# A change to a kernel

A Trainium2 kernel in raw Bass. Each change is traced through the code before it is run; then its result is given, and at the end why.

## The inputs

From the reference program:

~~~python
kernel_name = 'mk_cond_seq_d2_seqx_r2_87fb6e'
~~~

The reference program's inputs, by name, type and shape:

~~~text
x: float32 [8, 512, 512]
cond_2048: float32 [8, 1024]
mask_BxSx1_fk1: float32 [8, 512, 1]
mask_BxS_ik0: int32 [8, 512]
L0_cond_ln_w: float32 [512]
L0_cond_ln_b: float32 [512]
L0_cond_Wq: float32 [512, 512]
L0_cond_bq: float32 [512]
L0_cond_Wk: float32 [512, 512]
L0_cond_bk: float32 [512]
L0_cond_Wv: float32 [512, 512]
L0_cond_bv: float32 [512]
L0_cond_W_emb: float32 [1024, 1024]
L0_cond_b_emb: float32 [1024]
L0_cond_ln2_w: float32 [512]
L0_cond_ln2_b: float32 [512]
L0_cond_W_out: float32 [512, 512]
L0_cond_b_out: float32 [512]
L1_cond_norm_scale: float32 [512]
L1_cond_norm_bias: float32 [512]
L1_cond_Wq: float32 [512, 512]
L1_cond_bq: float32 [512]
L1_cond_Wk: float32 [512, 512]
L1_cond_bk: float32 [512]
L1_cond_Wv: float32 [512, 512]
L1_cond_bv: float32 [512]
L1_cond_film_emb_W: float32 [1024, 1024]
L1_cond_film_emb_b: float32 [1024]
L1_cond_film_norm_scale: float32 [512]
L1_cond_film_norm_bias: float32 [512]
L1_cond_film_out_W: float32 [512, 512]
L1_cond_film_out_b: float32 [512]
~~~

## The kernel

This version passes the check below. Parts that the changes do not touch are left out, as marked.

~~~python
from contextlib import ExitStack
import concourse.bass as bass
from concourse import mybir
P = 128
LAYERS = 2
B, S, D, E = 8, 512, 512, 1024
T = S // P
C = D // P
KE = E // P
UNITS = LAYERS * B
HEADS = (8, 16)
# ... lines 12 to 23 stand in the diff
ALU = mybir.AluOpType
ACT = mybir.ActivationFunctionType
AX_X = mybir.AxisListType.X
# ... lines 27 to 32 stand in the diff
assert len(SLOTS) % RING == 0
def order(u):
# ... lines 35 to 54 left out
        before, n = order(now)[place]
        if slot(before, n) == slot(name, i):
            return before.rstrip("'"), n, now + OFFSET[before.rstrip("'")] - (before == "O'")
def build(nc, x_d, emb_d, mask0_d, mask1_d, maskcol0_d, maskcol1_d, w_d, bias_d, wemb_d, cols_d, ident_d, blocks_d, out_d):
    with ExitStack() as ctx:
        def sb(name, shape, dt):
            return ctx.enter_context(nc.sbuf_tensor("sb_" + name, shape, dt))
        def sem(name):
            return ctx.enter_context(nc.semaphore(name))
        x = sb("x", [P, B * T, D], F32)
        w_hi = [sb(f"w_hi{i}", [P, C, D], F16) for i in range(5)]
        w_lo = [sb(f"w_lo{i}", [P, C, D], F16) for i in range(5)]
        w_stage = sb("w_stage", [P, C, D], F32)
        xh_or_h = sb("xh_or_h", [P, T, D], F32)
# ... lines 69 to 72 left out
        xt_hi = sb("xt_hi", [P, C, S], F16)
        xt_lo = sb("xt_lo", [P, C, S], F16)
        ht_hi = sb("ht_hi", [P, C, S], F16)
        ht_lo = sb("ht_lo", [P, C, S], F16)
        att = sb("att", [P, C, P], F32)
        tanh = sb("tanh", [P, 2, S], F32)
        mask_raw = sb("mask_raw", [P, S], F32)
        mask_add = sb("mask_add", [P, S], F32)
# ... lines 81 to 90 stand in the diff
        film_now = sb("film_now", [P, 4, C], F32)
        mask_cols = sb("mask_cols", [P, LAYERS, B, T], F32)
        mask_int = sb("mask_int", [P, B, T], I32)
        mask_now = sb("mask_now", [P, T], F32)
        emb = sb("emb", [P, KE, B], F32)
        emb_half = sb("emb_half", [P, KE, B], F32)
        emb_tanh = sb("emb_tanh", [P, KE, B], F32)
        film_f = sb("film_f", [P, 2 * C, B], F32)
        film_g = sb("film_g", [P, C, B], F32)
        film_s = sb("film_s", [P, C, B], F32)
        peak = sb("peak", [P, LAYERS, 8], F32)
        peak_all = sb("peak_all", [P, LAYERS, 8], F32)
        scale_up = sb("scale_up", [P, LAYERS, 8], F32)
# ... lines 104 to 112 stand in the diff
        k_shift = sb("k_shift", [P, C], F32)
        k_sum = sb("k_sum", [P, C], F32)
# ... lines 115 to 118 left out
        minus_half = sb("minus_half", [P, T], F32)
        x_stats = sb("x_stats", [P, T, 6], F32)
# ... lines 121 to 127 stand in the diff
        y_var = sb("y_var", [P, T], F32)
        y_rstd = sb("y_rstd", [P, T], F32)
        y_add = sb("y_add", [P, T], F32)
# ... lines 131 to 137 stand in the diff
            return x[:, bass.ds(b * T, T), :] if not isinstance(b, int) else x[:, b * T:b * T + T, :]
        def xt(b, t):
            return x[:, bass.ds(b * T + t, 1), :].squeeze(1) if not isinstance(b, int) else x[:, b * T + t, :]
        def batch(unit, layer):
            return unit - layer * B
        last_ht_hi, last_ht_lo = xt_hi, xt_lo
# ... lines 144 to 165 stand in the diff
        q_max_ready, q_centred, q_exp, q_summed, q_recip_ready = (
            sem("q_max_ready"), sem("q_centred"), sem("q_exp"), sem("q_summed"), sem("q_recip_ready"))
        x_stats_ready, x_mv_ready, x_var_ready, x_rstd_ready, x_affine_ready = (
# ... lines 169 to 179 stand in the diff
        @block.sync
        def _(sp):
            def load_mask(layer, b):
                src = (mask0_d, mask1_d)[layer]
                row = src[b:b + 1, :] if isinstance(b, int) else src[bass.ds(b, 1), :]
                dst = mask_raw[:] if layer == 0 else mask_raw[:].bitcast(I32)
                sp.dma_start(dst, row.broadcast_to([P, S])).then_inc(mask_loaded, 16)
# ... lines 187 to 208 stand in the diff
                    sp.wait_ge(mask_ready, u + 1)
                    load_mask(following, batch(u + 1, following))
                if back == 1:
                    sp.wait_ge(x_new, 4 * u)
                    store(batch(u - 1, 1))
# ... lines 214 to 216 left out
            def load_x(b, loaded):
                sp.dma_start(xu(b), x_d[b].rearrange("(t p) d -> p t d", p=P)).then_inc(loaded, 16)
# ... lines 219 to 224 left out
            sp.dma_start(mask_int[:], maskcol1_d).then_inc(cols_loaded, 16)
            sp.dma_start(emb[:], emb_d).then_inc(cols_loaded, 16)
            load_w(0, V_)
            load_mask(0, 0)
            load_w(0, Q_)
# ... lines 230 to 248 stand in the diff
            for t in range(T):
                sp.wait_ge(x_new, 4 * (UNITS - 1) + t + 1)
                sp.dma_start(out_d[B - 1, t * P:t * P + P, :], xt(B - 1, t)).then_inc(out_stored, 16)
            sp.wait_ge(out_stored, 16 * (B - 1 + T))
        @block.tensor
        def _(pe):
            def take_bank(name, i, u):
                before = previous_user(name, i, u)
                if before is not None:
                    stage, n, unit = before
                    pe.wait_ge(FREES[stage], 4 * unit + n + 1)
                return bank(name, i)
            def product(out, pairs):
                for n, (lhs, rhs) in enumerate(pairs):
                    last = nc.tensor.matmul(out, lhs, rhs, start=(n == 0), stop=(n == len(pairs) - 1))
# ... lines 264 to 283 stand in the diff
                    last = nc.tensor.transpose(out[:, j * P:j * P + P], source(i, j), ident[:])
                last.then_inc(done[name], 1)
            def turn_x(u):
                for i in range(C):
# ... lines 288 to 317 stand in the diff
                    pe.wait_ge(q_exp, 4 * u + i + 1)
                    turn("QT", i, u, lambda t, c: q[:, t, c * P:c * P + P])
                pe.wait_ge(att_ready, u + 1)
                for t in range(T):
                    pe.wait_ge(qt_ready, 4 * u + t + 1)
                    out = take_bank("Y", t, u)
                    for c in range(C):
# ... lines 325 to 347 stand in the diff
                    pe.wait_ge(k_normed, 4 * (batch(u, 1) + 1))
                for i in range(T):
# ... lines 350 to 358 stand in the diff
                    pe.wait_ge(att_ready, u)
                for c in range(C):
                    f = slice(c * P, c * P + P)
                    left, right = (kt_or_y, v) if front == 0 else (v, kt_or_y)
                    last = product(att_ps[:, c, :], [(left[:, t, f], right[:, t, f]) for t in range(T)])
                last.then_inc(att_summed, 1)
                if following is not None:
# ... lines 366 to 376 stand in the diff
                banks = [take_bank("YT", i, u) for i in range(C)]
                for t in range(T):
                    pe.wait_ge(yh_ready, 4 * (u - 1) + t + 1)
# ... lines 380 to 386 left out
                for c in range(C):
                    pe.wait_ge(ht_lo_ready, 4 * (u - 1) + c + 1)
                    for i in range(T):
# ... lines 390 to 392 left out
                        last = nc.tensor.matmul(banks[i], last_ht_lo[:, c, s], hi[:, c, :], start=False, stop=(c == C - 1))
# ... lines 394 to 410 stand in the diff
            step(UNITS - 1, 1, 1, None)
            last_step(UNITS, 1)
        @block.vector
        def _(dve):
            links = [0]
            def link(ins):
                links[0] += 1
                ins.then_inc(dve_chain, 1)
                dve.wait_ge(dve_chain, links[0])
# ... lines 420 to 422 left out
            def power(layer, n):
# ... lines 424 to 466 stand in the diff
                link(nc.vector.tensor_scalar(film_f[:, 0:C, :], film_f[:, 0:C, :], 1.0, None, ALU.add))
                link(nc.vector.tensor_tensor(film_g[:], film_f[:, 0:C, :], wide(LN2_W), ALU.mult))
                link(nc.vector.tensor_tensor(film_s[:], film_f[:, 0:C, :], wide(LN2_B), ALU.mult))
                link(nc.vector.tensor_tensor(film_s[:], film_s[:], film_f[:, C:2 * C, :], ALU.add))
                link(nc.vector.tensor_reduce(peak[:, layer, 4:5], film_g[:].rearrange("p c b -> p (c b)"), AX_X, ALU.max,
                                             apply_absolute_value=True))
# ... lines 473 to 489 left out
            def x_statistics(unit, layer):
# ... lines 491 to 495 left out
                wait_here(x_stats_ready, 4 * (unit + 1), 4)
                for t in range(T):
                    nc.vector.bn_aggr(x_mean_var[:, t, :], x_stats[:, t, :]).then_inc(x_mv_ready, 1)
                dve.wait_ge(x_mv_ready, 4 * (unit + 1))
# ... lines 500 to 512 stand in the diff
                    dve.wait_ge(x_biased, unit + 1)
                    b = batch(unit, back)
                    for t in tiles:
                        dve.wait_ge(done["O"], 4 * unit + t + 1)
                        nc.vector.scalar_tensor_tensor(out=xt(b, t), in0=bank("O", t), scalar=down_o[:, back:back + 1],
                                                       in1=xt(b, t), op0=ALU.mult, op1=ALU.add).then_inc(x_new, 1)
                if back is not None:
                    dve.wait_ge(y_rstd_ready, u)
                    nc.vector.scalar_tensor_tensor(out=y_add[:], in0=y_mean_var[:, :, 0], scalar=-1.0, in1=y_rstd[:],
                                                   op0=ALU.mult, op1=ALU.mult).then_inc(y_affine_ready, 1)
# ... lines 523 to 528 stand in the diff
                    if front == 0:
                        nc.vector.tensor_scalar(mask_add[:], mask_raw[:], 1.0, mask_scale[:], ALU.subtract, ALU.mult
# ... lines 531 to 538 left out
                    for i in range(C):
                        wait_here(done["K"], 4 * u + i + 1, i)
# ... lines 541 to 560 stand in the diff
                    dve.wait_ge(k_exp, 4 * (u + 1))
# ... lines 562 to 567 left out
                if back is not None:
                    for c in range(C):
                        dve.wait_ge(film_read, 4 * (u - 1) + c + 1)
                        nc.vector.scalar_tensor_tensor(out=xh_or_h[:, c, :], in0=tanh[:, c % 2, :], scalar=1.0,
# ... lines 572 to 596 stand in the diff
                    by_head = lambda a: a.rearrange("p (h e) -> p h e", h=heads)
                    wide = lambda a: a.unsqueeze(2).broadcast_to([P, heads, D // heads])
                    for t in range(T):
                        dve.wait_ge(done["Q"], 4 * u + t + 1)
                        nc.vector.scalar_tensor_tensor(out=q[:, t, :], in0=bank("Q", t), scalar=scale_down[:, front, Q_:Q_ + 1],
                                                       in1=bias_q[front][:], op0=ALU.mult, op1=ALU.add).then_inc(q_biased, 1)
                        dve.wait_ge(q_biased, 4 * u + t + 1)
                        nc.vector.tensor_reduce(q_max[:, t, 0:heads], by_head(q[:, t, :]), AX_X, ALU.max).then_inc(q_max_ready, 1)
# ... lines 605 to 612 stand in the diff
                    if front == 0:
                        for c in range(C):
                            last = nc.vector.scalar_tensor_tensor(out=att[:, c, :], in0=att_ps[:, c, :],
                                                                  scalar=k_recip[:, c:c + 1], in1=blocks[:, 0, :],
                                                                  op0=ALU.mult, op1=ALU.mult)
# ... lines 618 to 627 stand in the diff
                        nc.vector.tensor_reduce(q_sum[:, t, 0:heads], by_head(q[:, t, :]), AX_X, ALU.add).then_inc(q_summed, 1)
                    dve.wait_ge(q_summed, 4 * (u + 1))
# ... lines 630 to 636 left out
                if front is not None:
# ... lines 638 to 649 left out
                    dve.wait_ge(y_mv_ready, 4 * (u + 1))
# ... lines 651 to 689 stand in the diff
            with dve.Fori(B + 1, UNITS - 1) as u:
                step(u, 1, 1, 1)
# ... lines 692 to 694 left out
        def _(act):
            def split_high(layer, m):
                act.wait_ge(w_scale_ready, 4 * layer + m + 1)
                if layer == 1 and m != K_:
# ... lines 699 to 717 stand in the diff
                    nc.scalar.copy((ht_hi if front is not None else last_ht_hi)[:, c, :], xh_or_h[:, c, :]).then_inc(ht_hi_ready, 1)
                if back is not None:
# ... lines 720 to 730 left out
                if back is not None:
                    act.wait_ge(film_now_ready, u)
                    for c in range(C):
# ... lines 734 to 736 left out
                        nc.scalar.activation(tanh[:, c % 2, :], bank("YT", c), ACT.Tanh, bias=film_now[:, 1, c:c + 1],
                                             scale=film_now[:, 0, c:c + 1])
                        nc.scalar.activation(xh_or_h[:, c, :], bank("YT", c), ACT.Identity, bias=film_now[:, 3, c:c + 1],
                                             scale=film_now[:, 2, c:c + 1]).then_inc(film_read, 1)
                        if c and front is None:
# ... lines 742 to 749 stand in the diff
                        act.wait_ge(done["KT"], 4 * u + t + 1)
                        nc.scalar.activation(kt_or_y[:, t, :], bank("KT", t), ACT.Copy, scale=mask_now[:, t:t + 1]
                                             ).then_inc(kt_ready, 1)
                if following is not None:
                    normalise_x(u + 1, following, u if back is not None else None)
                if front is not None:
                    for t in range(T):
# ... lines 757 to 767 stand in the diff
                        nc.scalar.copy(k_or_qt[:, t, :], bank("QT", t)).then_inc(qt_ready, 1)
                if prep == 1:
                    split_high(1, Q_)
# ... lines 771 to 784 stand in the diff
                step(u, 1, 1, 1)
# ... lines 786 to 788 left out
        def _(pool):
# ... lines 790 to 795 stand in the diff
                nc.gpsimd.tensor_tensor(xu(b), xu(b), bias_o[layer][:].unsqueeze(1).broadcast_to([P, T, D]), ALU.add
                                        ).then_inc(x_biased, 1)
# ... lines 798 to 803 stand in the diff
            def step(u, front, back, following, prep=None):
# ... lines 805 to 812 stand in the diff
                    hi, lo = (ht_hi, ht_lo) if front is not None else (last_ht_hi, last_ht_lo)
                    for c in range(C):
# ... lines 815 to 836 stand in the diff
            pool.wait_ge(row_bias_loaded[1], 48)
# ... lines 838 to 882 left out
~~~

## The check

Each version is built for the chip and then run in the instruction-level simulator with its race detector on. The run must end, and the outputs must be finite and agree with the reference within bounds. A version can fail by a data race, a semaphore race, a deadlock, NaN or inf, wrong values, a read of memory that it has not written, or a refusal by the build. The simulator fills memory that was never written with NaN and refuses most reads of bytes that still belong to an earlier tile. The race detector takes semaphore waits and drains, with what follows from them, as order. Queue order serves between TensorE's matmuls and transposes, except in the row-tile case below; on another engine it does not order a compute instruction's write after an earlier compute instruction's read, whatever the distance. It also counts as data races, when nothing orders them, two engines on one PSUM bank and 32-partition quadrant, reads included; two matmuls from different row tiles of one tiling mode into one bank and quadrant; and two Pool instructions in which different Q7 cores both read or both write the same 16 partitions, the cores being counted from each operand's start partition. A wait on an engine's compute instruction covers its earlier compute instructions. Most reads of SBUF or PSUM bytes last written under another tensor's name are refused, padding included.

## Change 1, to the kernel above

~~~diff
--- before.py
+++ after.py
@@ -12,12 +12,11 @@
 EPS = 1e-5
 RING = 6
 UP = 2.0**13
-X_SCALE = 2.0**11
 NORM_MAX = float(D) ** 0.5 * 1.001
 MASK_ADD = 1e6
 MASKED_OUT = -3e38
 EXP_BITS = 0x7F800000
-TINY = 2.0**-60
+TINY = 2.0**-38
 F32 = mybir.dt.float32
 F16 = mybir.dt.float16
 I32 = mybir.dt.int32
@@ -27,6 +26,7 @@
 RMAX = bass.bass_isa.ReduceOp.max
 LN_W, LN_B, B_K, LN2_W, LN2_B, B_EMB = 0, 4, 8, 12, 16, 20
 COLS = 28
+LN = 7
 STAGES = [("K", 0), ("YT", -1), ("V", 0), ("KT", 0), ("Q", 0), ("XT", 1), ("O", -1), ("QT", 0), ("Y", 0)]
 OFFSET = dict(STAGES)
 SLOTS = [(name, i) for name, _ in STAGES for i in range(4)]
@@ -81,10 +81,9 @@
         bias_q = [sb(f"bias_q{i}", [P, D], F32) for i in range(LAYERS)]
         bias_v = [sb(f"bias_v{i}", [P, D], F32) for i in range(LAYERS)]
         bias_o = [sb(f"bias_o{i}", [P, D], F32) for i in range(LAYERS)]
-        bias_k = sb("bias_k", [P, LAYERS, C], F32)
         wemb = sb("wemb", [P, 2, KE, P], F32)
         cols = sb("cols", [P, LAYERS, COLS], F32)
-        lnb_wide = sb("lnb_wide", [P, C, P], F32)
+        ln_now = sb("ln_now", [P, LAYERS, 2, C], F32)
         ident = sb("ident", [P, P], F32)
         blocks = sb("blocks", [P, LAYERS, P], F32)
         film = [sb(f"film{i}", [P, B, 4, C], F32) for i in range(LAYERS)]
@@ -104,9 +103,6 @@
         scale_down = sb("scale_down", [P, LAYERS, 8], F32)
         down_o = sb("down_o", [P, LAYERS], F32)
         mask_scale = sb("mask_scale", [P, 1], F32)
-        row_peak = sb("row_peak", [P, C], F32)
-        w_scale = sb("w_scale", [P, C], F32)
-        ones = sb("ones", [P, C], F32)
         warm = sb("warm", [P, 1], F32)
         k_max = sb("k_max", [P, C], F32)
         k_top = sb("k_top", [P, C], F32)
@@ -121,7 +117,6 @@
         x_mean_var = sb("x_mean_var", [P, T, 2], F32)
         x_var = sb("x_var", [P, T], F32)
         x_rstd = sb("x_rstd", [P, T], F32)
-        x_mul = sb("x_mul", [P, T], F32)
         x_add = sb("x_add", [P, T], F32)
         y_stats = sb("y_stats", [P, T, 6], F32)
         y_mean_var = sb("y_mean_var", [P, T, 2], F32)
@@ -131,7 +126,7 @@
         spare = sb("spare", [P, 6], F32)
         ring = [ctx.enter_context(nc.psum_tensor(f"ring{i}", [P, 512], F32)) for i in range(RING)]
         att_ps = ctx.enter_context(nc.psum_tensor("att_ps", [P, C, P], F32))
-        prep_ps = ctx.enter_context(nc.psum_tensor("prep_ps", [P, 512], F32))
+        film_ps = ctx.enter_context(nc.psum_tensor("film_ps", [P, 2 * C * B], F32))
         def bank(name, i):
             return ring[slot(name, i)][:]
         def xu(b):
@@ -144,22 +139,24 @@
         K_, V_, Q_, O_ = range(4)
         HELD = ((0, 1, 2, 3), (4, 0, 1, 2))
         stages = ((w_stage, kt_or_y, v, w_stage), (w_stage,) * 4)
+        wemb0 = x[:, 4 * T:8 * T, :].rearrange("p (k h) d -> p k (h d)", k=KE)
         x0_loaded, x1_loaded, x_loaded = sem("x0_loaded"), sem("x1_loaded"), sem("x_loaded")
         cols_loaded = sem("cols_loaded")
         row_bias_loaded = [sem(f"row_bias_loaded{i}") for i in range(LAYERS)]
         w_loaded = [sem(f"w_loaded{i}") for i in range(4)]
+        wemb0_loaded = sem("wemb0_loaded")
         wemb_loaded = [sem(f"wemb_loaded{i}") for i in range(2)]
         mask_loaded = sem("mask_loaded")
         out_stored = sem("out_stored")
         done = {name: sem("pe_" + name) for name, _ in STAGES}
         att_summed = sem("att_summed")
-        bias_summed, film_summed = sem("bias_summed"), sem("film_summed")
+        film_summed = sem("film_summed")
         k_masked, film_read, v_ready, kt_ready = sem("k_masked"), sem("film_read"), sem("v_ready"), sem("kt_ready")
-        q_biased, xt_lo_ready, x_new, qt_ready = sem("q_biased"), sem("xt_lo_ready"), sem("x_new"), sem("qt_ready")
+        q_biased, xn_ready, x_new, qt_ready = sem("q_biased"), sem("xn_ready"), sem("x_new"), sem("qt_ready")
         y_ready = sem("y_ready")
-        FREES = {"K": k_masked, "YT": film_read, "V": v_ready, "KT": kt_ready, "Q": q_biased, "XT": xt_lo_ready,
+        FREES = {"K": k_masked, "YT": film_read, "V": v_ready, "KT": kt_ready, "Q": q_biased, "XT": xn_ready,
                  "O": x_new, "QT": qt_ready, "Y": y_ready}
-        att_ready, bias_read, film_ps_read = sem("att_ready"), sem("bias_read"), sem("film_ps_read")
+        att_ready, film_ps_read = sem("att_ready"), sem("film_ps_read")
         mask_ready, mask_now_ready, film_now_ready = sem("mask_ready"), sem("mask_now_ready"), sem("film_now_ready")
         k_normed = sem("k_normed")
         k_top_ready, k_shift_ready, k_exp, k_recip_ready = sem("k_top_ready"), sem("k_shift_ready"), sem("k_exp"), sem("k_recip_ready")
@@ -169,11 +166,13 @@
             sem("x_stats_ready"), sem("x_mv_ready"), sem("x_var_ready"), sem("x_rstd_ready"), sem("x_affine_ready"))
         y_stats_ready, y_mv_ready, y_var_ready, y_rstd_ready, y_affine_ready = (
             sem("y_stats_ready"), sem("y_mv_ready"), sem("y_var_ready"), sem("y_rstd_ready"), sem("y_affine_ready"))
-        xh_ready, yh_ready, xt_hi_ready = sem("xh_ready"), sem("yh_ready"), sem("xt_hi_ready")
+        xh_ready, yh_ready = sem("xh_ready"), sem("yh_ready")
+        xt_hi_ready, xt_lo_ready = sem("xt_hi_ready"), sem("xt_lo_ready")
         h_ready, ht_hi_ready, ht_lo_ready, x_biased = sem("h_ready"), sem("ht_hi_ready"), sem("ht_lo_ready"), sem("x_biased")
         w_peak, w_peak_all, w_scale_ready, w_hi_ready, w_ready = (
             sem("w_peak"), sem("w_peak_all"), sem("w_scale_ready"), sem("w_hi_ready"), sem("w_ready"))
         film_peak, film_peak_all = sem("film_peak"), sem("film_peak_all")
+        ln_peak, ln_peak_all, ln_ready = sem("ln_peak"), sem("ln_peak_all"), sem("ln_ready")
         consts_ready, emb_tanh_ready, emb_ready = sem("consts_ready"), sem("emb_tanh_ready"), sem("emb_ready")
         dve_chain = sem("dve_chain")
         block = ctx.enter_context(nc.Block())
@@ -187,22 +186,18 @@
             def load_w(layer, m):
                 if (layer, m) == (0, O_):
                     sp.wait_ge(w_ready, 1)
-                    sp.wait_ge(bias_summed, 1)
-                elif (layer, m) == (1, K_):
-                    sp.wait_ge(w_ready, 4)
                 elif layer:
                     sp.wait_ge(w_ready, 4 * layer + m)
-                    sp.wait_ge(bias_summed, 3 * layer + m)
                 sp.dma_start(stages[layer][m][:], w_d[layer][m].rearrange("(c p) n -> p c n", p=P)).then_inc(w_loaded[m], 16)
             def load_row_biases(layer):
                 for dst, src in zip((bias_v, bias_q, bias_o), bias_d[layer]):
                     sp.dma_start(dst[layer][:], src.rearrange("(a d) -> a d", a=1).broadcast_to([P, D])).then_inc(
                         row_bias_loaded[layer], 16)
-            def load_wemb(layer):
-                for j in range(2 * C):
-                    if layer or j >= 2:
-                        sp.wait_ge(film_summed, 2 * C * layer + j - 1)
-                    sp.dma_start(wemb[:, j % 2], wemb_d[layer].rearrange("(k p) n -> p k n", p=P)[:, :, j * P:j * P + P]
+            def load_wemb1(js):
+                for j in js:
+                    if j >= 2:
+                        sp.wait_ge(film_summed, 2 * C + j - 1)
+                    sp.dma_start(wemb[:, j % 2], wemb_d[1].rearrange("(k p) n -> p k n", p=P)[:, :, j * P:j * P + P]
                                  ).then_inc(wemb_loaded[j % 2], 16)
             def step(u, back, following):
                 if following is not None:
@@ -230,19 +225,23 @@
             load_row_biases(0)
             load_x(1, x1_loaded)
             load_w(0, O_)
-            for b in range(2, B):
+            sp.dma_start(wemb0, wemb_d[0].rearrange("(k p) n -> p k n", p=P)).then_inc(wemb0_loaded, 16)
+            load_row_biases(1)
+            for b in range(2, 4):
                 load_x(b, x_loaded)
-            load_row_biases(1)
+            load_wemb1(range(2))
+            step(0, None, 0)
+            sp.wait_ge(film_summed, 2 * C)
+            for b in range(4, B):
+                load_x(b, x_loaded)
             load_w(1, K_)
-            step(0, None, 0)
-            load_wemb(0)
             with sp.Fori(1, B - 1) as u:
                 step(u, 0, 0)
             step(B - 1, 0, 1)
             for m in (V_, Q_, O_):
                 load_w(1, m)
             step(B, 0, 1)
-            load_wemb(1)
+            load_wemb1(range(2, 2 * C))
             with sp.Fori(B + 1, UNITS - 1) as u:
                 step(u, 1, 1)
             step(UNITS - 1, 1, None)
@@ -264,20 +263,24 @@
                 return last
             def split_pairs(lhs_hi, lhs_lo, rhs_hi, rhs_lo):
                 return [p for c in range(C) for p in ((lhs_hi(c), rhs_hi(c)), (lhs_hi(c), rhs_lo(c)), (lhs_lo(c), rhs_hi(c)))]
-            def project_features(name, u, m, layer):
+            def nothing(i):
+                pass
+            def project_features(name, u, m, layer, between=nothing):
                 hi, lo = w_hi[HELD[layer][m]], w_lo[HELD[layer][m]]
                 for i in range(C):
                     f = slice(i * P, i * P + P)
                     out = take_bank(name, i, u)
                     product(out, split_pairs(lambda c: hi[:, c, f], lambda c: lo[:, c, f],
                                              lambda c: xt_hi[:, c, :], lambda c: xt_lo[:, c, :])).then_inc(done[name], 1)
-            def project_tokens(name, u, m, layer, a_hi, a_lo, tiles=range(T)):
+                    between(i)
+            def project_tokens(name, u, m, layer, a_hi, a_lo, tiles=range(T), between=nothing):
                 hi, lo = w_hi[HELD[layer][m]], w_lo[HELD[layer][m]]
                 for i in tiles:
                     s = slice(i * P, i * P + P)
                     out = take_bank(name, i, u)
                     product(out, split_pairs(lambda c: a_hi[:, c, s], lambda c: a_lo[:, c, s],
                                              lambda c: hi[:, c, :], lambda c: lo[:, c, :])).then_inc(done[name.rstrip("'")], 1)
+                    between(i)
             def turn(name, i, u, source):
                 out = take_bank(name, i, u)
                 for j in range(4):
@@ -288,30 +291,20 @@
                     if i == 0:
                         pe.wait_ge(xh_ready, 4 * (u + 2))
                     turn("XT", i, u, lambda c, t: xh_or_h[:, t, c * P:c * P + P])
-            def sum_bias(layer, m):
-                pe.wait_ge(w_loaded[m], 16 * (layer + 1))
-                n = 3 * layer + m
-                if m == V_:
-                    pe.wait_ge(consts_ready, 2 + layer)
-                if n:
-                    pe.wait_ge(bias_read, n)
-                if layer and m == K_:
-                    pe.wait_ge(film_ps_read, layer)
-                w = stages[layer][m]
-                if m == K_:
-                    for i in range(C):
-                        last = product(prep_ps[:, i:i + 1], [
-                            (w[:, c, i * P:i * P + P], cols[:, layer, LN_B + c:LN_B + c + 1]) for c in range(C)])
-                else:
-                    last = product(prep_ps[:], [(lnb_wide[:, c, :], w[:, c, :]) for c in range(C)])
-                last.then_inc(bias_summed, 1)
-            def sum_film(layer):
-                if layer == 0:
-                    pe.wait_ge(emb_ready, 1)
-                pe.wait_ge(bias_read, 3 * (layer + 1))
-                for j in range(2 * C):
-                    pe.wait_ge(wemb_loaded[j % 2], 16 * (C * layer + j // 2 + 1))
-                    product(prep_ps[:, j * B:j * B + B], [(wemb[:, j % 2, k, :], emb[:, k, :]) for k in range(KE)]
+            def sum_film(layer, js):
+                if js[0] == 0:
+                    if layer == 0:
+                        pe.wait_ge(emb_ready, 1)
+                        pe.wait_ge(wemb0_loaded, 16)
+                    else:
+                        pe.wait_ge(film_ps_read, 1)
+                for j in js:
+                    if layer == 0:
+                        w = wemb0[:, :, j * P:j * P + P]
+                    else:
+                        pe.wait_ge(wemb_loaded[j % 2], 16 * (j // 2 + 1))
+                        w = wemb[:, j % 2]
+                    product(film_ps[:, j * B:j * B + B], [(w[:, k, :], emb[:, k, :]) for k in range(KE)]
                             ).then_inc(film_summed, 1)
             def attend(u):
                 for i in range(T):
@@ -325,23 +318,23 @@
                         last = nc.tensor.matmul(out[:, c * P:c * P + P], k_or_qt[:, t, c * P:c * P + P], att[:, c, :],
                                                 start=True, stop=True)
                     last.then_inc(done["Y"], 1)
-            def step(u, front, back, following, prep=None):
-                first = prep == "first" or (isinstance(u, int) and u == 0)
+            def step(u, front, back, following, first=False):
+                def film_after(n):
+                    def between(i):
+                        if i % 2:
+                            sum_film(front, [n + i // 2])
+                    return between if first and front else nothing
                 pe.wait_ge(xt_lo_ready, 4 * (u + 1))
                 if first:
                     pe.wait_ge(w_ready, 4 * front + K_ + 1)
-                project_features("K", u, K_, front)
-                if prep == 1:
-                    sum_bias(1, K_)
-                if isinstance(u, int) and u == 0:
-                    sum_bias(0, Q_)
+                project_features("K", u, K_, front, film_after(0))
                 if back is not None:
                     pe.wait_ge(yh_ready, 4 * u)
                     for i in range(C):
                         turn("YT", i, u, lambda c, t: kt_or_y[:, t, c * P:c * P + P])
                 if first:
                     pe.wait_ge(w_ready, 4 * front + V_ + 1)
-                project_tokens("V", u, V_, front, xt_hi, xt_lo)
+                project_tokens("V", u, V_, front, xt_hi, xt_lo, between=film_after(2))
                 if front == 0:
                     pe.wait_ge(k_exp, 4 * (u + 1))
                 else:
@@ -350,9 +343,7 @@
                     turn("KT", i, u, lambda t, c: k_or_qt[:, c, t * P:t * P + P])
                 if first:
                     pe.wait_ge(w_ready, 4 * front + Q_ + 1)
-                project_tokens("Q", u, Q_, front, xt_hi, xt_lo)
-                if prep == 1:
-                    sum_bias(1, V_)
+                project_tokens("Q", u, Q_, front, xt_hi, xt_lo, between=film_after(4))
                 pe.wait_ge(kt_ready, 4 * (u + 1))
                 pe.wait_ge(v_ready, 4 * (u + 1))
                 if not isinstance(u, int) or u:
@@ -366,11 +357,12 @@
                     turn_x(u)
                 else:
                     attend(u)
+                if first and front == 0:
+                    sum_film(0, range(2 * C))
                 if back is not None:
                     pe.wait_ge(ht_lo_ready, 4 * u)
-                    project_tokens("O", u, O_, back, ht_hi, ht_lo, range(T if following is not None else T - 1))
-                if prep == 1:
-                    sum_bias(1, Q_)
+                    project_tokens("O", u, O_, back, ht_hi, ht_lo, range(T if following is not None else T - 1),
+                                   film_after(6))
                 if following is not None:
                     attend(u)
             def last_step(u, layer):
@@ -394,17 +386,13 @@
                         if c == C - 1:
                             last.then_inc(done["O"], 1)
             pe.wait_ge(cols_loaded, 96)
-            sum_bias(0, K_)
             turn_x(-1)
-            sum_bias(0, V_)
-            step(0, 0, None, 0)
-            sum_film(0)
+            step(0, 0, None, 0, first=True)
             pe.wait_ge(w_ready, O_ + 1)
             with pe.Fori(1, B - 1) as u:
                 step(u, 0, 0, 0)
-            step(B - 1, 0, 0, 1, prep=1)
-            step(B, 1, 0, 1, prep="first")
-            sum_film(1)
+            step(B - 1, 0, 0, 1)
+            step(B, 1, 0, 1, first=True)
             pe.wait_ge(w_ready, 4 + O_ + 1)
             with pe.Fori(B + 1, UNITS - 1) as u:
                 step(u, 1, 1, 1)
@@ -424,43 +412,51 @@
                 at = (slice(None), layer, slice(n, n + 1))
                 link(nc.vector.tensor_scalar(scale_down[at].bitcast(I32), peak_all[at].bitcast(I32), EXP_BITS, None, ALU.bitwise_and))
                 link(nc.vector.tensor_scalar(scale_up[at].bitcast(I32), scale_down[at].bitcast(I32), EXP_BITS, None, ALU.bitwise_xor))
-            def read_bias(layer, m):
-                dve.wait_ge(bias_summed, 3 * layer + m + 1)
-                if m == K_:
-                    ins = nc.vector.tensor_tensor(bias_k[:, layer, :], prep_ps[:, 0:C], cols[:, layer, B_K:B_K + C], ALU.add)
-                else:
-                    dve.wait_ge(row_bias_loaded[layer], 48)
-                    row = (None, bias_v, bias_q)[m][layer]
-                    ins = nc.vector.tensor_tensor(row[:], prep_ps[:], row[:], ALU.add)
-                ins.then_inc(bias_read, 1)
             def find_peak(layer, m):
                 dve.wait_ge(w_loaded[m], 16 * (layer + 1))
-                link(nc.vector.tensor_reduce(row_peak[:], stages[layer][m][:], AX_X, ALU.max, apply_absolute_value=True))
-                if m != O_:
-                    link(nc.vector.tensor_tensor(row_peak[:], row_peak[:], cols[:, layer, LN_W:LN_W + C], ALU.mult))
-                link(nc.vector.tensor_reduce(peak[:, layer, m:m + 1], row_peak[:], AX_X, ALU.max, apply_absolute_value=True))
-                nc.vector.tensor_scalar(peak[:, layer, m:m + 1], peak[:, layer, m:m + 1], TINY, None, ALU.max).then_inc(w_peak, 1)
+                at = peak[:, layer, m:m + 1]
+                link(nc.vector.tensor_reduce(at, stages[layer][m][:].rearrange("p c n -> p (c n)"), AX_X, ALU.max,
+                                             apply_absolute_value=True))
+                nc.vector.tensor_scalar(at, at, TINY, None, ALU.max).then_inc(w_peak, 1)
             def find_scale(layer, m):
                 dve.wait_ge(w_peak_all, 4 * layer + m + 1)
                 power(layer, m)
-                up = scale_up[:, layer, m:m + 1]
-                weights = ones[:] if m == O_ else cols[:, layer, LN_W:LN_W + C]
-                nc.vector.tensor_scalar(w_scale[:], weights, up, UP, ALU.mult, ALU.mult).then_inc(w_scale_ready, 1)
-                down = scale_down[:, layer, m:m + 1]
-                link(nc.vector.tensor_scalar(down, down, 0.5 / UP if m == O_ else 0.5 / UP / X_SCALE, None, ALU.mult))
+                up, down = scale_up[:, layer, m:m + 1], scale_down[:, layer, m:m + 1]
+                nc.vector.tensor_scalar(up, up, UP, None, ALU.mult).then_inc(w_scale_ready, 1)
+                if m == O_:
+                    link(nc.vector.tensor_scalar(down, down, 0.5 / UP, None, ALU.mult))
+                else:
+                    link(nc.vector.tensor_scalar(down, down, 0.5 / UP, scale_down[:, layer, LN:LN + 1], ALU.mult, ALU.mult))
                 if layer == 0 and m == K_:
-                    link(nc.vector.tensor_scalar(mask_scale[:], up, UP * X_SCALE, MASK_ADD, ALU.mult, ALU.mult))
+                    dve.wait_ge(w_scale_ready, 1)
+                    link(nc.vector.tensor_scalar(mask_scale[:], up, scale_up[:, layer, LN:LN + 1], MASK_ADD, ALU.mult, ALU.mult))
             def split_low(layer, m):
                 for c in range(C):
                     dve.wait_ge(w_hi_ready, 4 * (4 * layer + m) + c + 1)
                     last = nc.vector.scalar_tensor_tensor(out=w_lo[HELD[layer][m]][:, c, :], in0=stages[layer][m][:, c, :],
-                                                          scalar=w_scale[:, c:c + 1], in1=w_hi[HELD[layer][m]][:, c, :],
+                                                          scalar=scale_up[:, layer, m:m + 1], in1=w_hi[HELD[layer][m]][:, c, :],
                                                           op0=ALU.mult, op1=ALU.subtract)
                 last.then_inc(w_ready, 1)
+            def ln_peaks(layer):
+                for n, at in ((4, LN_W), (5, LN_B)):
+                    link(nc.vector.tensor_reduce(peak[:, layer, n:n + 1], cols[:, layer, at:at + C], AX_X, ALU.max,
+                                                 apply_absolute_value=True))
+                at = peak[:, layer, LN:LN + 1]
+                link(nc.vector.scalar_tensor_tensor(out=at, in0=peak[:, layer, 4:5], scalar=NORM_MAX,
+                                                    in1=peak[:, layer, 5:6], op0=ALU.mult, op1=ALU.add))
+                nc.vector.tensor_scalar(at, at, TINY, None, ALU.max).then_inc(ln_peak, 1)
+            def ln_scales(layer):
+                dve.wait_ge(ln_peak_all, layer + 1)
+                power(layer, LN)
+                up, down = scale_up[:, layer, LN:LN + 1], scale_down[:, layer, LN:LN + 1]
+                link(nc.vector.tensor_scalar(up, up, UP, None, ALU.mult))
+                link(nc.vector.tensor_scalar(down, down, 0.5 / UP, None, ALU.mult))
+                nc.vector.tensor_scalar(ln_now[:, layer, 0, :], cols[:, layer, LN_W:LN_W + C], up, None, ALU.mult).then_inc(ln_ready, 1)
+                nc.vector.tensor_scalar(ln_now[:, layer, 1, :], cols[:, layer, LN_B:LN_B + C], up, None, ALU.mult).then_inc(ln_ready, 1)
             def prepare_film(layer):
                 wide = lambda at: cols[:, layer, at:at + C].unsqueeze(2).broadcast_to([P, C, B])
                 dve.wait_ge(film_summed, 2 * C * (layer + 1))
-                ins = nc.vector.tensor_tensor(film_f[:], prep_ps[:, 0:2 * C * B].rearrange("p (j b) -> p j b", b=B),
+                ins = nc.vector.tensor_tensor(film_f[:], film_ps[:, 0:2 * C * B].rearrange("p (j b) -> p j b", b=B),
                                               cols[:, layer, B_EMB:B_EMB + 2 * C].unsqueeze(2).broadcast_to([P, 2 * C, B]), ALU.add)
                 ins.then_inc(film_ps_read, 1)
                 dve.wait_ge(film_ps_read, layer + 1)
@@ -500,13 +496,8 @@
                 nc.vector.tensor_scalar(x_var[:], x_mean_var[:, :, 1], EPS, None, ALU.add).then_inc(x_var_ready, 1)
             def x_affine(unit):
                 dve.wait_ge(x_rstd_ready, unit + 1)
-                nc.vector.tensor_scalar(x_mul[:], x_rstd[:], X_SCALE, None, ALU.mult).then_inc(x_affine_ready, 1)
-                nc.vector.scalar_tensor_tensor(out=x_add[:], in0=x_mean_var[:, :, 0], scalar=-X_SCALE, in1=x_rstd[:],
+                nc.vector.scalar_tensor_tensor(out=x_add[:], in0=x_mean_var[:, :, 0], scalar=-1.0, in1=x_rstd[:],
                                                op0=ALU.mult, op1=ALU.mult).then_inc(x_affine_ready, 1)
-            def x_low_part(unit):
-                for c in range(C):
-                    dve.wait_ge(xt_hi_ready, 4 * unit + c + 1)
-                    nc.vector.tensor_tensor(xt_lo[:, c, :], bank("XT", c), xt_hi[:, c, :], ALU.subtract).then_inc(xt_lo_ready, 1)
             def step(u, front, back, following, prep=None):
                 u_is_first = isinstance(u, int) and u == 0
                 def residual(tiles, unit):
@@ -523,6 +514,8 @@
                     b = batch(u - 1, back)
                     src = film[back][:, b] if isinstance(b, int) else film[back][:, bass.ds(b, 1)].squeeze(1)
                     nc.vector.tensor_copy(film_now[:], src).then_inc(film_now_ready, 1)
+                if front is None:
+                    residual(range(T - 1), u - 2)
                 if front is not None:
                     heads = HEADS[front]
                     dve.wait_ge(mask_loaded, 16 * (u + 1))
@@ -541,20 +534,20 @@
                         nc.vector.tensor_tensor_reduce(k_or_qt[:, i, :], bank("K", i), mask_add[:],
                                                        scale_down[:, front, K_:K_ + 1], -3.4e38, ALU.add, ALU.max,
                                                        k_max[:, i:i + 1]).then_inc(k_masked, 1)
+                    bias_k = cols[:, front, B_K:B_K + C]
                     dve.wait_ge(k_masked, 4 * (u + 1))
-                    nc.vector.tensor_tensor(k_top[:], k_max[:], bias_k[:, front, :], ALU.add).then_inc(k_top_ready, 1)
+                    nc.vector.tensor_tensor(k_top[:], k_max[:], bias_k, ALU.add).then_inc(k_top_ready, 1)
                     dve.wait_ge(k_top_ready, u + 1)
-                    nc.vector.tensor_tensor(k_shift[:], bias_k[:, front, :], k_top[:], ALU.subtract).then_inc(k_shift_ready, 1)
-                if prep:
-                    find_peak(1, K_ if prep == 1 else O_)
+                    nc.vector.tensor_tensor(k_shift[:], bias_k, k_top[:], ALU.subtract).then_inc(k_shift_ready, 1)
+                if prep == 1:
+                    find_peak(1, K_)
                 if u_is_first:
                     split_low(0, V_)
-                    read_bias(0, V_)
                     find_peak(0, Q_)
                 if following is not None:
                     x_statistics(u + 1, following)
-                if prep:
-                    find_scale(1, K_ if prep == 1 else O_)
+                if prep == 1:
+                    find_scale(1, K_)
                 if u_is_first:
                     find_scale(0, Q_)
                 if front is not None:
@@ -572,25 +565,24 @@
                                                        in1=xh_or_h[:, c, :], op0=ALU.add, op1=ALU.mult).then_inc(h_ready, 1)
                         if front is None and c == 1:
                             residual((T - 1,), u - 2)
-                if prep:
-                    split_low(1, K_ if prep == 1 else O_)
-                if prep == 1:
-                    read_bias(1, K_)
+                    if front is None:
+                        residual(range(T), u - 1)
+                if prep == 1:
+                    split_low(1, K_)
                 if u_is_first:
                     split_low(0, Q_)
-                    read_bias(0, Q_)
                     find_peak(0, O_)
                 if front is not None:
                     for t in range(T):
                         dve.wait_ge(done["V"], 4 * u + t + 1)
                         nc.vector.scalar_tensor_tensor(out=v[:, t, :], in0=bank("V", t), scalar=scale_down[:, front, V_:V_ + 1],
                                                        in1=bias_v[front][:], op0=ALU.mult, op1=ALU.add).then_inc(v_ready, 1)
-                if prep == 1:
-                    find_peak(1, V_)
+                if prep:
+                    find_peak(1, V_ if prep == 1 else O_)
                 if following is not None:
                     x_affine(u + 1)
-                if prep == 1:
-                    find_scale(1, V_)
+                if prep:
+                    find_scale(1, V_ if prep == 1 else O_)
                 if u_is_first:
                     find_scale(0, O_)
                 if front is not None:
@@ -605,8 +597,8 @@
                         dve.wait_ge(q_max_ready, 4 * u + t + 1)
                         nc.vector.tensor_tensor(by_head(q[:, t, :]), by_head(q[:, t, :]), wide(q_max[:, t, 0:heads]),
                                                 ALU.subtract).then_inc(q_centred, 1)
-                    if prep == 1:
-                        split_low(1, V_)
+                    if prep:
+                        split_low(1, V_ if prep == 1 else O_)
                     if u_is_first:
                         split_low(0, O_)
                     dve.wait_ge(att_summed, u + 1)
@@ -618,10 +610,6 @@
                     else:
                         last = nc.vector.tensor_tensor(att[:], att_ps[:], blocks[:, 1:2, :].broadcast_to([P, C, P]), ALU.mult)
                     last.then_inc(att_ready, 1)
-                if following is not None:
-                    x_low_part(u + 1)
-                if prep == 1:
-                    read_bias(1, V_)
                 if front is not None:
                     for t in range(T):
                         dve.wait_ge(q_exp, 4 * u + t + 1)
@@ -651,39 +639,33 @@
                     nc.vector.tensor_scalar(y_var[:], y_mean_var[:, :, 1], EPS, None, ALU.add).then_inc(y_var_ready, 1)
                 if prep == 1:
                     split_low(1, Q_)
-                    read_bias(1, Q_)
-                if back is not None and following is None:
-                    residual(range(T if front is None else T - 1), u - 1)
-            def widen_ln_b(layer):
-                nc.vector.tensor_copy(lnb_wide[:], cols[:, layer, LN_B:LN_B + C].unsqueeze(2).broadcast_to([P, C, P])
-                                      ).then_inc(consts_ready, 1)
             nc.vector.memset(minus_half[:], -0.5).then_inc(consts_ready, 1)
-            nc.vector.memset(ones[:], 1.0)
             dve.wait_ge(x0_loaded, 16)
             x_statistics(0, 0)
             dve.wait_ge(cols_loaded, 96)
-            widen_ln_b(0)
+            ln_peaks(0)
             x_affine(0)
+            ln_scales(0)
             find_peak(0, K_)
             link(nc.vector.tensor_scalar(mask_cols[:, 1], mask_int[:], 1.0, None, ALU.not_equal))
             link(nc.vector.tensor_scalar(emb_half[:], emb[:], 0.5, None, ALU.mult))
             find_scale(0, K_)
-            x_low_part(0)
             split_low(0, K_)
             find_peak(0, V_)
             find_scale(0, V_)
-            read_bias(0, K_)
             dve.wait_ge(emb_tanh_ready, 1)
             nc.vector.scalar_tensor_tensor(out=emb[:], in0=emb_tanh[:], scalar=1.0, in1=emb_half[:], op0=ALU.add, op1=ALU.mult
                                            ).then_inc(emb_ready, 1)
+            dve.wait_ge(row_bias_loaded[0], 48)
             dve.wait_ge(x1_loaded, 16)
             step(0, 0, None, 0)
+            ln_peaks(1)
             prepare_film(0)
+            ln_scales(1)
+            dve.wait_ge(row_bias_loaded[1], 48)
             dve.wait_ge(x_loaded, 16 * (B - 2))
             with dve.Fori(1, B - 1) as u:
                 step(u, 0, 0, 0)
-            dve.wait_ge(bias_summed, 3)
-            widen_ln_b(1)
             step(B - 1, 0, 0, 1, prep=1)
             step(B, 1, 0, 1, prep=2)
             prepare_film(1)
@@ -699,19 +681,25 @@
                     act.wait_ge(done[("K", "V", "Q")[HELD[1][m]]], 4 * B)
                 for c in range(C):
                     nc.scalar.activation(w_hi[HELD[layer][m]][:, c, :], stages[layer][m][:, c, :], ACT.Copy,
-                                         scale=w_scale[:, c:c + 1]).then_inc(w_hi_ready, 1)
+                                         scale=scale_up[:, layer, m:m + 1]).then_inc(w_hi_ready, 1)
             def normalise_x(unit, layer, after_h):
                 b = batch(unit, layer)
-                act.wait_ge(x_affine_ready, 2 * (unit + 1))
+                act.wait_ge(x_affine_ready, unit + 1)
                 if after_h is not None:
                     act.wait_ge(ht_lo_ready, 4 * after_h)
+                elif unit:
+                    act.wait_ge(xt_lo_ready, 4 * unit)
                 for t in range(T):
                     nc.scalar.activation(xh_or_h[:, t, :], xt(b, t), ACT.Identity, bias=x_add[:, t:t + 1],
-                                         scale=x_mul[:, t:t + 1]).then_inc(xh_ready, 1)
-            def x_high_part(unit):
+                                         scale=x_rstd[:, t:t + 1]).then_inc(xh_ready, 1)
+            def turned_x(unit, layer):
+                act.wait_ge(done["XT"], 4 * (unit + 1))
                 for c in range(C):
-                    act.wait_ge(done["XT"], 4 * unit + c + 1)
-                    nc.scalar.copy(xt_hi[:, c, :], bank("XT", c)).then_inc(xt_hi_ready, 1)
+                    nc.scalar.activation(xh_or_h[:, c, :], bank("XT", c), ACT.Identity, bias=ln_now[:, layer, 1, c:c + 1],
+                                         scale=ln_now[:, layer, 0, c:c + 1]).then_inc(xn_ready, 1)
+                for c in range(C):
+                    act.wait_ge(xn_ready, 4 * unit + c + 1)
+                    nc.scalar.copy(xt_hi[:, c, :], xh_or_h[:, c, :]).then_inc(xt_hi_ready, 1)
             def step(u, front, back, following, prep=None):
                 def high(c):
                     act.wait_ge(h_ready, 4 * (u - 1) + c + 1)
@@ -742,8 +730,8 @@
                             high(c - 1)
                     for c in range(C) if front is not None else (C - 1,):
                         high(c)
-                if prep:
-                    split_high(1, K_ if prep == 1 else O_)
+                if prep == 1:
+                    split_high(1, K_)
                 if front is not None:
                     act.wait_ge(mask_now_ready, u + 1)
                     for t in range(T):
@@ -757,11 +745,11 @@
                         act.wait_ge(q_centred, 4 * u + t + 1)
                         nc.scalar.activation(q[:, t, :], q[:, t, :], ACT.Exp).then_inc(q_exp, 1)
                 if following is not None:
-                    x_high_part(u + 1)
+                    turned_x(u + 1, following)
                 if isinstance(u, int) and u == 0:
                     split_high(0, O_)
-                if prep == 1:
-                    split_high(1, V_)
+                if prep:
+                    split_high(1, V_ if prep == 1 else O_)
                 if front is not None:
                     for t in range(T):
                         act.wait_ge(done["QT"], 4 * u + t + 1)
@@ -771,14 +759,16 @@
             act.wait_ge(consts_ready, 1)
             nc.scalar.activation(warm[:], minus_half[:, 0:1], ACT.Tanh)
             normalise_x(0, 0, None)
-            x_high_part(0)
             split_high(0, K_)
+            act.wait_ge(ln_ready, 2)
+            turned_x(0, 0)
             act.wait_ge(cols_loaded, 96)
             nc.scalar.activation(emb_tanh[:], emb[:], ACT.Tanh, scale=0.5).then_inc(emb_tanh_ready, 1)
             split_high(0, V_)
             step(0, 0, None, 0)
             with act.Fori(1, B - 1) as u:
                 step(u, 0, 0, 0)
+            act.wait_ge(ln_ready, 4)
             step(B - 1, 0, 0, 1, prep=1)
             step(B, 1, 0, 1, prep=2)
             with act.Fori(B + 1, UNITS - 1) as u:
@@ -790,6 +780,10 @@
             def x_power(unit):
                 pool.wait_ge(x_var_ready, unit + 1)
                 nc.gpsimd.tensor_tensor(x_rstd[:], x_var[:], minus_half[:], ALU.pow).then_inc(x_rstd_ready, 1)
+            def x_low_part(unit):
+                for c in range(C):
+                    pool.wait_ge(xt_hi_ready, 4 * unit + c + 1)
+                    nc.gpsimd.tensor_tensor(xt_lo[:, c, :], xh_or_h[:, c, :], xt_hi[:, c, :], ALU.subtract).then_inc(xt_lo_ready, 1)
             def add_bias(unit, layer):
                 b = batch(unit, layer)
                 pool.wait_ge(xh_ready, 4 * (unit + 1))
@@ -798,6 +792,9 @@
             def prepare_w(layer, m):
                 pool.wait_ge(w_peak, 4 * layer + m + 1)
                 nc.gpsimd.partition_all_reduce(peak_all[:, layer, m:m + 1], peak[:, layer, m:m + 1], P, RMAX).then_inc(w_peak_all, 1)
+            def prepare_ln(layer):
+                pool.wait_ge(ln_peak, layer + 1)
+                nc.gpsimd.partition_all_reduce(peak_all[:, layer, LN:LN + 1], peak[:, layer, LN:LN + 1], P, RMAX).then_inc(ln_peak_all, 1)
             def prepare_film(layer):
                 pool.wait_ge(film_peak, layer + 1)
                 nc.gpsimd.partition_all_reduce(peak_all[:, layer, 6:7], peak[:, layer, 6:7], P, RMAX).then_inc(film_peak_all, 1)
@@ -805,8 +802,8 @@
                 if back is not None:
                     pool.wait_ge(y_var_ready, u)
                     nc.gpsimd.tensor_tensor(y_rstd[:], y_var[:], minus_half[:], ALU.pow).then_inc(y_rstd_ready, 1)
-                if prep:
-                    prepare_w(1, K_ if prep == 1 else O_)
+                if prep == 1:
+                    prepare_w(1, K_)
                 if following is not None:
                     x_power(u + 1)
                 if back is not None:
@@ -815,22 +812,27 @@
                         pool.wait_ge(ht_hi_ready, 4 * (u - 1) + c + 1)
                         nc.gpsimd.tensor_tensor(lo[:, c, :], xh_or_h[:, c, :], hi[:, c, :], ALU.subtract
                                                 ).then_inc(ht_lo_ready, 1)
-                if prep == 1:
-                    prepare_w(1, V_)
+                if prep:
+                    prepare_w(1, V_ if prep == 1 else O_)
                 if following is not None:
                     add_bias(u + 1, following)
+                    x_low_part(u + 1)
                 if prep == 1:
                     prepare_w(1, Q_)
             pool.wait_ge(consts_ready, 1)
             x_power(0)
+            prepare_ln(0)
             prepare_w(0, K_)
+            x_low_part(0)
             prepare_w(0, V_)
             prepare_w(0, Q_)
             x_power(1)
-            prepare_w(0, O_)
             pool.wait_ge(row_bias_loaded[0], 48)
             add_bias(0, 0)
+            prepare_w(0, O_)
             add_bias(1, 0)
+            x_low_part(1)
+            prepare_ln(1)
             prepare_film(0)
             with pool.Fori(1, B - 1) as u:
                 step(u, 0, 0, 0)
~~~

### Trace

1. Hunks in order.
- Constants: `X_SCALE` goes, `TINY` becomes 2^-38, `LN = 7`.
- SBUF: `bias_k`, `lnb_wide`, `row_peak`, `w_scale`, `ones`, `x_mul` go; `ln_now` (64 B) comes. PSUM: `prep_ps` becomes `film_ps` [P, 64].
- `wemb0` is a view of `x` tiles 16..31. New semaphores: `wemb0_loaded`, `xn_ready`, `ln_peak`, `ln_peak_all`, `ln_ready`; `FREES["XT"]` is `xn_ready`.
- SP: waits on `bias_summed` go; loads of x 4..7 and of the layer 1 embedding weights move.
- PE: `sum_bias` goes; `sum_film` runs in step 0 and between the projections of step B.
- DVE: weights take one scale per matrix, new `ln_peaks`/`ln_scales`, no `x_low_part`, O's preparation later, the final residuals moved.
- ACT: `turned_x` applies the norm weights after the transpose. Pool: `x_low_part`, `prepare_ln`, moved `prepare_w`.

2. The `wemb0` view: x has 32 tiles of 512; tiles 16..31 with k=8, h=2 give [P, 8, 1024], matching E=1024 rows and 2C*P=1024 columns. The name stays `x`, and PE waits `wemb0_loaded, 16`. Could x 4..7 land on it too early? SP does `wait_ge(film_summed, 2 * C)` = 8, and step 0 issues `sum_film(0, range(8))`, which gives exactly 8. SP's `step(0, None, 0)` before that wait needs `mask_ready` from DVE only. DVE waits `x_loaded` 96 = 16*6 after step 0. Closed.

3. Layer 1 film. In step B, K gives j=0,1 after i=1,3, V gives 2,3, Q gives 4,5, O gives 6,7. Thresholds `16*(j//2+1)` are 16 for j=0, 32 for j=2, 64 for j=7; there are four loads per slot. SP loads j=2 after `film_summed` 9, j=7 after 14. Does SP reach it while PE stands inside V? SP first needs `w_ready` 7, from `split_low(1, Q_)` in DVE step B-1, then `mask_ready` B+1 from the early part of DVE step B. Neither needs V of unit B. PE writes `film_ps` again after `film_ps_read` 1, incremented after step 0. Groups are complete before another starts in that bank, so clearing bits over the bank (the Trainium skill's PSUM page) spoils no open sum. The ring takes six banks, `att_ps` one, this the eighth.

4. `xh_or_h` now carries the normalised x, its transposed affine form and h. For unit 1: `normalise_x` waits `xt_lo_ready` 4, hence Pool has finished reading unit 0 and ACT's copies precede it by `xt_hi_ready`. For unit 5: `ht_lo_ready` 16 covers Pool's reads of h. `turned_x` overwrites after `done["XT"]` 4*(unit+1), all four transposes, so PE has read it. The film Identity writes it after YT; could Pool still be in `x_low_part(u)`? PE issues YT only after `xt_lo_ready, 4*(u+1)`. ACT's exact YT wait stands in lines left out, but reading that bank needs it. For the last step, PE's wait at UNITS-1 serves.

5. `xt_hi` and `xt_lo`: PE reads them for unit u in K, V, Q, then issues `turn_x(u)`. ACT waits all XT before rewriting `xt_hi`, and Pool waits `xt_hi_ready`. PE's wait on `xt_lo_ready` brings both. The XT bank is now read by ACT alone, and `xn_ready` has the same four counts per unit.

6. ACT now reads `x_rstd` directly. Could Pool overwrite it? In the loop, Pool's `x_power(u+1)` follows `add_bias(u)`, which waits `xh_ready, 4*(u+1)`. In the prologue `x_power(1)` comes before `add_bias(0, 0)`, an apparent hole. But `x_low_part(0)` stands in front and waits `xt_hi_ready` 1..4, whose ACT instructions follow `normalise_x(0)`. A wait covers earlier ACT instructions, so it is ordered. `x_add` is rewritten after `x_rstd_ready`, behind the same chain. `x_affine_ready` has one increment per unit and threshold unit+1.

7. Prologue order. DVE statistics, `ln_peaks(0)`, `x_affine(0)`, `ln_scales(0)`; Pool `x_power(0)`, `prepare_ln(0)`, `prepare_w(0, K_)`, `x_low_part(0)`. ACT: `normalise_x`, `split_high(0, K_)` on `w_scale_ready` 1, then `ln_ready` 2, `turned_x`. PE transposes at `xh_ready` 4. Pool's V, Q preparation comes after; DVE needs V's only after `split_low(0, K_)`, which needs ACT alone. No cycle.

8. Step 0 stages. V sits in `kt_or_y`: ACT overwrites it after KT, behind PE's `w_ready` 2. Q sits in `v`: `split_low(0, Q_)` reads it, then DVE writes v. The queue does not order that, but `find_peak(0, O_)` links between them, and the `dve_chain` wait covers earlier DVE work. The O load waits `w_ready` 1; load (1, K_) waits 4.

9. Steps B-1 and B: DVE `split_low(1, V_)` or O waits ACT after `turned_x`, before DVE's att. `turned_x` needs XT, which needs kt, v and freed banks, including two Q banks; all four `q_biased` and `q_centred` precede the split. PE's turn does not wait `att_ready` of this unit. `split_high` waits on K, V or Q at 4B; O in step B finds Q already at 4B. Pool's `prepare_w(1, V_)` needs `find_peak`, placed before `x_affine` on DVE; its DMA needs `w_ready` 5. `ln_ready` 4 precedes step B-1 on ACT, and DVE reaches it after step 0, with Pool's `prepare_ln(1)` then `prepare_film(0)` in DVE's order.

10. Numbers. up*down = 2 from the XOR of exponents. A peak is scaled below 4*2^13 = 32768, inside fp16. Each down gets 0.5/UP, so the product undoes both. `mask_scale` at worst is 2^52 * 2^52 * 1e6 < 2^124, finite. `NORM_MAX`*max w + max b bounds the output. `cols` B_K replaces the folded bias since LN b now rides in x, and rows are waited by `row_bias_loaded` 48 for both layers. `peak` cells 4, 5 are reused by film after a linked read.

11. Final residuals: unit UNITS-2 tiles 0..2 now run at the start of the last step, tile 3 at c==1, then unit UNITS-1. The order and count of `x_new` are kept. Before them DVE waits `y_rstd_ready`, from Pool and `y_var`; `attend(UNITS-1)` precedes O on PE, so nothing cycles. SP's stores wait x_new 4*(UNITS-1) and on.

12. Removed DVE waits on `xt_hi_ready`: `mask_now` rewrites stay ordered by `q_exp`, `film_now` by `film_read`. The new Pool subtraction is SBUF only with equal partitions on all operands.

13. The riskiest access is the `x_rstd` rewrite in the prologue, closed by `pool.wait_ge(xt_hi_ready, ...)` in `x_low_part(0)`; next is `xh_or_h` under Pool's read, closed by PE's `xt_lo_ready` wait. No fault is found; the forecast is a pass, with some doubt from the lines left out.

Verdict before the run: it passes the check (chance of passing: 85 in 100).

### Result

The version passed the check.

## Why change 1 passed

A near version deadlocked:

~~~text
DeadlockException: Deadlock detected!
simulate(): machine quiescent with 38 timeline(s) still parked — deadlock:
  core 0 I-159: parked on SemWait { wait: SyncWait { sync_type: semaphore, id: 132, ant_name: Some("x_new"), wait_mode: sem_ge_imm, wait_value: Some(60), wait_reg: None }, receive_overhead_ns: 0 }
  core 0 I-2353: parked on SemWait { wait: SyncWait { sync_type: semaphore, id: 134, ant_name: Some("y_ready"), wait_mode: sem_ge_imm, wait_value: Some(61), wait_reg: None }, receive_overhead_ns: 29 }
[cut]
~~~

From that version to this one:

~~~diff
--- before.py
+++ after.py
@@ -611,5 +611,5 @@
                         last = nc.vector.tensor_tensor(att[:], att_ps[:], blocks[:, 1:2, :].broadcast_to([P, C, P]), ALU.mult)
                     last.then_inc(att_ready, 1)
-                if following is not None:
+                if front is not None:
                     for t in range(T):
                         dve.wait_ge(q_exp, 4 * u + t + 1)
~~~

The easiest place to break is the DVE block whose neighbour the change deletes. `if following is not None:` with `x_low_part(u + 1)` goes, and what remains must be guarded by `if front is not None:`, over the `q_exp` loop, the `q_sum` reductions and `dve.wait_ge(q_summed, 4 * (u + 1))`. The call `step(UNITS - 1, 1, 1, None)` has a front but no following unit, and UNITS is 16, so only the `front` guard keeps that block for unit 15.

The near version had `following` there. Units 0 to 14 bring `y_ready` to 60; unit 15 skips the block, and one instruction stays parked on `y_ready` 61 = 4·15+1. That the missing softmax sums are what starves it is likely, since the lines between `q_summed` and `y_ready` are left out.

The other parked wait follows. SP waits `x_new` 4·15 = 60 before storing unit 14. The change puts unit 14's tiles 0 to 2 at the head of the last step; tile 3 stands at `c == 1`, after `film_read` of unit 15, which needs Y of unit 15. In the passing version that chain completes. The deciding guard comes from the code; the parked values come from the message.

On a chip. No chip run of this version is shown, and a pass in the simulator leaves that open.

The trace in hindsight. The forecast was right. Steps 6 and 4 closed the two riskiest reuses, `x_rstd` and `xh_or_h`, by real waits; step 11 followed the moved residuals and said that nothing cycles. The trace never tested the guard left over the `q_sum` block for unit 15, where the near version hung, so its pass rests partly on a place not examined. Step 4's exact YT wait on ACT and step 9's bank assignment rested on left-out lines. The simulator pass settles these for the checker.

To carry over. When a guarded block is removed beside another guarded block, check that the surviving block kept its own condition, and run the peeled step where `front` is set and `following` is None through every wait that depends on it.
